# A change to a kernel

A Trainium2 kernel in raw Bass. Each change is traced through the code before it is run; then its result is given, and at the end why.

## The inputs

From the reference program:

~~~python
kernel_name = 'mk_lm_tower_d1_tok_ids256_r4_10e1e6'
~~~

The reference program's inputs, by name, type and shape:

~~~text
x: int32 [16, 512]
itok_BS_0_23: int32 [16, 512]
itok_BS_0_11: int32 [16, 512]
itok_BS_0_30: int32 [16, 512]
L0_tok_hw: float32 [4, 3]
L0_tok_ph: float32 [4, 3]
L0_tok_W1: float32 [24, 128]
L0_tok_b1: float32 [128]
L0_tok_W2: float32 [128, 64]
L0_tok_b2: float32 [64]
L0_tok_gamma: float32 [64]
L0_tok_beta: float32 [64]
L0_tok_Wres: float32 [24, 64]
L0_tok_bres: float32 [64]
L0_attn_Wq: float32 [512, 64]
L0_attn_Wk: float32 [64, 64]
L0_attn_Wv: float32 [64, 64]
L0_attn_Wo: float32 [64, 512]
L0_ffn_router_w1: float32 [64, 32]
L0_ffn_router_b1: float32 [32]
L0_ffn_router_w2: float32 [32, 6]
L0_ffn_router_b2: float32 [6]
L0_ffn_expert_w1: float32 [6, 64, 64]
L0_ffn_expert_b1: float32 [6, 64]
L0_ffn_expert_w2: float32 [6, 64, 64]
L0_ffn_expert_b2: float32 [6, 64]
L0_ffn_expert_w3: float32 [6, 64, 64]
L0_ffn_expert_b3: float32 [6, 64]
~~~

## The kernel

This version passes the check below. Parts that the changes do not touch are left out, as marked.

~~~python
import math
from contextlib import ExitStack
import numpy as np
import concourse.bass as bass
from concourse import mybir
B, S, C = 16, 512, 64
HEADS, KD = 8, 64
NE = 6
EP = NE // 2
HARM, PERIODS = 3, (7.0, 24.0, 12.0, 1.0)
FD = 2 * HARM * len(PERIODS)
FR = FD + 1
PAIRS = B // 2
TOK = 2 * S
HP = 2 * HEADS
HH = HP // 2
SLOTS = 4 * HP
PV_AT, MT_AT, TURN_AT = 13, 19, 22
GROUPS = 4
GCOL = B * S // GROUPS
LN_EPS = 1e-5
SCORE_SCALE = float(np.float32(1.0) / np.sqrt(KD // HEADS).astype(np.float32))
LAYOUT, WIDTH = {}, 0
for _name, _w in (("wv", 128), ("rw1", 128), ("e1", EP * 128), ("fourier", 7), ("wq", HEADS * 128),
                  ("wk", 128), ("wo", 4 * C), ("w1", 128), ("wres", 128), ("w2", C), ("gamma", C),
                  ("beta", C), ("rw2", NE), ("rb1", 1), ("e1b", EP), ("e2", EP * 128), ("e2b", EP),
                  ("e3", EP * 128), ("e3b", NE * C), ("ident", 128), ("rank", NE)):
    LAYOUT[_name] = (WIDTH, WIDTH + _w)
    WIDTH += _w
SPLIT = LAYOUT["e1"][1]
EARLY = LAYOUT["wq"][0]
P_H1, P_TOK, P_LNA, P_LNA2, P_LNB, P_LNB2 = (0, 2), (4, 6), 7, 10, 18, 21
P_T, P_V = (25, 27), (29, 31)
F_FIN, F_LN, F_LN2, F_T, F_R, F_L = 16, 17, 21, (25, 27), (29, 31), 33
F_GATE = 35
F_H1 = {(0, 0): 35, (0, 1): 36, (0, 2): 38, (1, 0): 43, (1, 1): 45, (1, 2): 46}
F_H2 = {(0, 0): 39, (0, 1): 41, (0, 2): 42, (1, 0): 48, (1, 1): 49, (1, 2): 51}
F_Y = (44, 46, 48, 50, 53, 55, 57, 59)
def tower(nc, ids, consts, out):
    F32, F32R, I32 = mybir.dt.float32, mybir.dt.float32r, mybir.dt.int32
    ALU, ACT, AX = mybir.AluOpType, mybir.ActivationFunctionType, mybir.AxisListType
    feat_dram = nc.dram_tensor("feat_scratch", (GROUPS, FR, GCOL), F32, kind="Internal").ap()
    ctx = ExitStack()
    with ctx:
        def sb(name, shape, dt=F32):
            return ctx.enter_context(nc.sbuf_tensor(name, shape, dt))
        def pb(name):
            return ctx.enter_context(nc.psum_tensor(name, [128, 512], F32))
        def sem(name):
            return ctx.enter_context(nc.semaphore(name))
        cst = sb("cst", [128, WIDTH])
        def k(name):
            return cst[:, LAYOUT[name][0]:LAYOUT[name][1]]
# ... lines 54 to 73 left out
        woz = sb("woz", [128, 2, 8, C])
        mt = sb("mt", [128, S])
        m = sb("m", [128, 2, 2, 4, HEADS, C])
        flat = m[:, :, :, :, :, :].rearrange("q a b j n c -> q (a b j n c)")
# ... lines 78 to 80 left out
        x2 = sb("x2", [128, 8, 2, C])
        xh = sb("xh", [128, TOK], F32R)
        xl = sb("xl", [128, TOK], F32R)
        rh = sb("rh", [128, TOK])
        gt = sb("gt", [128, 9, 8, NE])
        gs = sb("gs", [128, 10, 8])
        e1t = sb("e1t", [128, EP, S])
        e2t = sb("e2t", [128, EP, TOK])
        y = sb("y", [128, 2, NE, C])
# ... lines 90 to 92 left out
        m_bank, g_bank, r_bank, f_bank = pb("m_bank"), pb("g_bank"), pb("r_bank"), pb("f_bank")
# ... lines 94 to 97 left out
        (score, maxed, expd, rzd, wozd, pvd, mtd, turned_ps, mevd, gps, ghi, glo) = [
            sem(x) for x in ("score", "maxed", "expd", "rzd", "wozd", "pvd", "mtd", "turned_ps", "mevd", "gps", "ghi", "glo")]
        (h1_ps, h1_sb, tok_ps, tok_sb, h_sb, t_ps, kh_sb, kl_sb, v_ps, v_sb) = [
            sem(x) for x in ("h1_ps", "h1_sb", "tok_ps", "tok_sb", "h_sb", "t_ps", "kh_sb", "kl_sb", "v_ps", "v_sb")]
        ln_dve = [sem(f"ln_dve{n}") for n in range(3)]
        ln_pool = [sem(f"ln_pool{n}") for n in range(3)]
        (fin_ps, hatt_sb, x2t_ps, xh_sb, xl_sb, rh_ps, rh_sb, l_ps, gate, gate_act) = [
            sem(x) for x in ("fin_ps", "hatt_sb", "x2t_ps", "xh_sb", "xl_sb", "rh_ps", "rh_sb", "l_ps", "gate", "gate_act")]
        (e1_ps, e1_sb, e2_ps, e2_sb, y_ps, y_sb, y_pool, gated) = [
            sem(x) for x in ("e1_ps", "e1_sb", "e2_ps", "e2_sb", "y_ps", "y_sb", "y_pool", "gated")]
        LN_DVE, LN_POOL = 4, (6, 5, 5)
        GATE = 22
        def wait(eng, s, value):
            if isinstance(value, int) and value <= 0:
                return
            eng.wait_ge(s, value)
        block = ctx.enter_context(nc.Block())
        @block.sync
        def _(sp):
            sp.dma_start(ids_sb[:, :], ids).then_inc(load_ids, 16)
            sp.dma_start(cst[:, 0:EARLY], consts[:, 0:EARLY]).then_inc(load_cst, 16)
            sp.dma_start(cst[:, EARLY:], consts[:, EARLY:]).then_inc(load_cst2, 16)
            sp.wait_ge(feats, 1)
            for q in range(GROUPS):
                sp.dma_start(feat_dram[q, :, :], ang[32 * q:32 * q + FR, :]).then_inc(stored, 16)
            sp.wait_ge(stored, 16 * GROUPS)
            sp.wait_ge(feat_zero, 1)
            def fetch(i, grp, half):
                wait(sp, tok_ps, 2 * i)
                sp.dma_start(feat[0:FR, :], feat_dram[grp, :, half * TOK:(half + 1) * TOK]).then_inc(feat_in, 16)
            def store(i):
                sp.wait_ge(y_pool, 40 * i + 40)
                for b2 in range(2):
                    dst = out[2 * i + b2, :, :].rearrange("(h d) c -> d h c", d=KD)
                    sp.dma_start(dst, o[64 * b2:64 * b2 + 64, :, :]).then_inc(stored, 16)
            fetch(0, 0, 0)
            fetch(1, 0, 1)
            fetch(2, 1, 0)
            with sp.Fori(1, PAIRS - 3, 2) as i:
                fetch(i + 2, (i + 1) // 2, 1)
                store(i - 1)
                fetch(i + 3, (i + 3) // 2, 0)
                store(i)
            fetch(PAIRS - 1, GROUPS - 1, 1)
            for n in range(PAIRS - 4, PAIRS):
                store(n)
            sp.wait_ge(stored, 16 * GROUPS + 32 * PAIRS)
        @block.tensor
        def _(pe):
            wsl = {"wv": wsp[:, LAYOUT["wv"][0]:LAYOUT["wv"][1]],
                   "rw1": wsp[:, LAYOUT["rw1"][0]:LAYOUT["rw1"][1]],
                   "e1": wsp[:, LAYOUT["e1"][0]:LAYOUT["e1"][1]]}
            def both(dst, weights, high, low):
                pe.matmul(dst, weights, high, start=True, stop=False)
                return pe.matmul(dst, weights, low, start=False, stop=True)
            def scores(i, par, c):
                n, mm = c // 4, c % 4
                if mm == 0:
                    pe.wait_ge(glo, HP * i + n + 1)
                wait(pe, expd, SLOTS * i + c - 3)
                both(s_bank[mm][:, :], g[:, n % 2, mm * 128:(mm + 1) * 128],
                     kh[:, par, n // HEADS, :], kl[:, par, n // HEADS, :]).then_inc(score, 1)
            def queries(i, par, n):
                wait(pe, glo, HP * i + n)
                if n % 2 == 1:
                    wait(pe, mevd, HH * i + (n - 5) // 2)
                if n == 0:
                    wait(pe, kl_sb, 4 * i + 4)
                both(g_bank[:, :], qk[:, n % HEADS, :], kh[:, par, n // HEADS, :],
                     kl[:, par, n // HEADS, :]).then_inc(gps, 1)
            def pv(i, a, mm):
                if mm == 0:
                    pe.wait_ge(wozd, 2 * (HH * i + a) + 2)
                    wait(pe, mtd, HH * i + a)
                for hh in range(2):
                    last = pe.matmul(m_bank[64 * hh:64 * hh + 64, :], woz[:, a % 2, 4 * hh + mm, :],
                                     p[:, 8 * (a % 2) + 4 * hh + mm, :], start=(mm == 0), stop=(mm == 3))
                last.then_inc(pvd, 1)
            def turn(i, a, latest):
                pe.wait_ge(mtd, HH * i + a + 1)
                pe.wait_ge(glo, latest)
                for jj in range(4):
                    last = pe.transpose(g_bank[:, jj * 128:(jj + 1) * 128], mt[:, jj * 128:(jj + 1) * 128], k("ident"))
                last.then_inc(turned_ps, 1)
            def prep(kk, par, slot):
                for c in range(2):
                    if slot == P_H1[c]:
                        if c == 0:
                            pe.wait_ge(feat_in, 16 * kk + 16)
                        else:
                            pe.wait_ge(h1_sb, 2 * kk + 1)
                        pe.matmul(r_bank[:, :], k("w1"), feat[:, c * S:(c + 1) * S], start=True,
                                  stop=True).then_inc(h1_ps, 1)
                    if slot == P_TOK[c]:
                        pe.wait_ge(h1_sb, 2 * kk + 2)
                        if c:
                            pe.wait_ge(tok_sb, 2 * kk + 1)
                        for t in range(4):
                            cols = slice((4 * c + t) * 128, (4 * c + t + 1) * 128)
                            pe.matmul(r_bank[:, t * 128:(t + 1) * 128], feat[:, cols], k("wres"), start=True,
                                      stop=False, skip_group_check=True)
                            last = pe.matmul(r_bank[:, t * 128:t * 128 + C], h1t[:, cols], k("w2"), start=False,
                                             stop=True, skip_group_check=True)
                        last.then_inc(tok_ps, 1)
                    if slot == P_T[c]:
                        if c == 0:
                            pe.wait_ge(ln_pool[1], 5 * kk + 5)
                        else:
                            pe.wait_ge(kl_sb, 4 * kk + 2)
                        for t in range(4):
                            src = xn[:, 4 * c + t, :, :].rearrange("q a c -> q (a c)")
                            last = pe.transpose(r_bank[:, t * 128:(t + 1) * 128], src, k("ident"))
                        last.then_inc(t_ps, 1)
                    if slot == P_V[c]:
                        if c == 0:
                            pe.wait_ge(kl_sb, 4 * kk + 4)
                        else:
                            pe.wait_ge(v_sb, 4 * kk + 2)
                        def by_value_row(x):
                            return x[:, par, c, :].rearrange("q (a b) -> q b a", a=8)
                        both(r_bank[:, :], wsl["wv"], by_value_row(kh), by_value_row(kl)).then_inc(v_ps, 1)
            def ffn(i, par, slot):
                if slot == F_FIN:
                    pe.wait_ge(mevd, HH * i + HH)
                    for jj in range(4):
                        for b2 in range(2):
                            last = pe.matmul(f_bank[64 * b2:64 * b2 + 64, :], v[:, par, b2, jj, :],
                                             m[:, par, b2, jj, :, :], start=(jj == 0), stop=(jj == 3))
                    last.then_inc(fin_ps, 1)
                for c in range(2):
                    if slot == F_T[c]:
                        if c == 0:
                            pe.wait_ge(ln_pool[2], 5 * i + 5)
                        else:
                            pe.wait_ge(xl_sb, 2 * i + 1)
                        for t in range(4):
                            src = x2[:, 4 * c + t, :, :].rearrange("q a c -> q (a c)")
                            last = pe.transpose(f_bank[:, t * 128:(t + 1) * 128], src, k("ident"))
                        last.then_inc(x2t_ps, 1)
                    if slot == F_R[c]:
                        pe.wait_ge(xl_sb, 2 * i + 2)
                        if c:
                            pe.wait_ge(rh_sb, 2 * i + 1)
                        both(f_bank[:, :], wsl["rw1"], xh[:, c * S:(c + 1) * S],
                             xl[:, c * S:(c + 1) * S]).then_inc(rh_ps, 1)
                if slot == F_L:
                    pe.wait_ge(rh_sb, 2 * i + 2)
                    for t in range(8):
                        last = pe.matmul(f_bank[:, t * NE:(t + 1) * NE], rh[:, t * 128:(t + 1) * 128], k("rw2"),
                                         start=True, stop=True)
                    last.then_inc(l_ps, 1)
                for c in range(2):
                    for e in range(EP):
                        if slot == F_H1[c, e]:
                            if c == 0 and e == 0:
                                pe.wait_ge(gate, GATE * i + 2)
                            elif e:
                                pe.wait_ge(e1_sb, 6 * i + 3 * c + e)
                            else:
                                pe.wait_ge(e2_sb, 6 * i + 3)
                            both(f_bank[:, :], wsl["e1"][:, e * 128:(e + 1) * 128], xh[:, c * S:(c + 1) * S],
                                 xl[:, c * S:(c + 1) * S]).then_inc(e1_ps, 1)
                        if slot == F_H2[c, e]:
                            if e == 0:
                                pe.wait_ge(e1_sb, 6 * i + 3 * c + 3)
                            else:
                                pe.wait_ge(e2_sb, 6 * i + 3 * c + e)
                            pe.matmul(f_bank[:, :], k("e2")[:, e * 128:(e + 1) * 128], e1t[:, e, :], start=True,
                                      stop=True).then_inc(e2_ps, 1)
            def ffn_out(i, slot, prepped):
                for t in range(8):
                    if slot == F_Y[t]:
                        if t == 0:
                            if prepped:
                                pe.wait_ge(v_sb, 4 * (i + 2) + 4)
                            else:
                                wait(pe, y_sb, 8 * i)
                        else:
                            pe.wait_ge(y_sb, 8 * i + t)
                        if t % 4 == 0:
                            pe.wait_ge(e2_sb, 6 * i + 3 * (t // 4) + 3)
                        for e in range(EP):
                            last = pe.matmul(r_bank[:, e * 128:(e + 1) * 128], e2t[:, e, t * 128:(t + 1) * 128],
                                             k("e3")[:, e * 128:(e + 1) * 128], start=True, stop=True)
                        last.then_inc(y_ps, 1)
            def body(i, par, prev, nxt):
                for slot in range(SLOTS):
                    scores(i, par, slot)
                    if slot % 4 == 0 and (slot + 4 < SLOTS or nxt):
                        if slot + 4 < SLOTS:
                            queries(i, par, slot // 4 + 1)
                        else:
                            queries(i + 1, 1 - par, 0)
                    if slot % 2 == PV_AT % 2:
                        if slot >= PV_AT:
                            pv(i, (slot - PV_AT) // 8, (SLOTS + slot - PV_AT) % 8 // 2)
                        elif prev:
                            pv(i - 1, (SLOTS + slot - PV_AT) // 8, (SLOTS + slot - PV_AT) % 8 // 2)
                    if slot % 8 == TURN_AT % 8:
                        latest = HP * i + min(slot // 4 + 2, HP + nxt)
                        if slot >= TURN_AT:
                            turn(i, (slot - TURN_AT) // 8, latest)
                        elif prev:
                            turn(i - 1, (SLOTS + slot - TURN_AT) // 8, latest)
                    if nxt:
                        prep(i + 1, 1 - par, slot)
                    if prev:
                        ffn(i - 1, 1 - par, slot)
                        ffn_out(i - 1, slot, nxt)
            pe.wait_ge(load_cst, 16)
            pe.wait_ge(load_cst2, 16)
            for n in range(HEADS):
                pe.matmul(s_bank[n // 4][:, (n % 4) * 128:(n % 4 + 1) * 128], k("wq")[:, n * 128:(n + 1) * 128],
                          k("wk"), start=True, stop=True).then_inc(qk_ps, 1)
            pe.wait_ge(wsplit, 2)
            for slot in range(P_V[1] + 1):
                prep(0, 0, slot)
            pe.wait_ge(qk_lo, 2)
            queries(0, 0, 0)
            body(0, 0, False, True)
            with pe.Fori(1, PAIRS - 1, 2) as i:
                body(i, 1, True, True)
                body(i + 1, 0, True, True)
            body(PAIRS - 1, 1, True, False)
            for slot in range(SLOTS):
                if slot < PV_AT and slot % 2 == PV_AT % 2:
                    pv(PAIRS - 1, (SLOTS + slot - PV_AT) // 8, (SLOTS + slot - PV_AT) % 8 // 2)
                if slot < TURN_AT and slot % 8 == TURN_AT % 8:
                    turn(PAIRS - 1, (SLOTS + slot - TURN_AT) // 8, HP * PAIRS)
                ffn(PAIRS - 1, 1, slot)
                ffn_out(PAIRS - 1, slot, False)
        @block.scalar
        def _(act):
            def exps(i, c):
                act.wait_ge(maxed, SLOTS * i + c + 1)
                wait(act, pvd, 4 * (HH * i + c // 8 - 2) + c % 4 + 1)
                nc.scalar.activation(p[:, c % 16, :], s_bank[c % 4][:, :], ACT.Exp, bias=nmax[:, c % 16:c % 16 + 1],
                                     accum_out=z[:, c // 8 % 2, c % 8:c % 8 + 1]).then_inc(expd, 1)
            def queries_high(i, n):
                act.wait_ge(gps, HP * i + n + 1)
                nc.scalar.copy(g[:, n % 2, :], g_bank[:, :]).then_inc(ghi, 1)
            def copy_mt(i, a):
                act.wait_ge(pvd, 4 * (HH * i + a) + 4)
                nc.scalar.copy(mt[:, :], m_bank[:, :]).then_inc(mtd, 1)
            def copy_m(i, par, a):
                act.wait_ge(turned_ps, HH * i + a + 1)
                nc.scalar.copy(m[:, par, a // 4, :, 2 * (a % 4):2 * (a % 4) + 2, :].rearrange("q j n c -> q j (n c)"),
                               g_bank[:, :].rearrange("q (j c) -> q j c", j=4)).then_inc(mevd, 1)
            def head_pairs(i, par, slot, inner, prev):
                if slot % 8 == MT_AT % 8:
                    if slot >= MT_AT:
                        if inner:
                            copy_mt(i, (slot - MT_AT) // 8)
                    elif prev:
                        copy_mt(i - 1, (SLOTS + slot - MT_AT) // 8)
                if slot % 8 == TURN_AT % 8:
                    if slot >= TURN_AT:
                        if inner:
                            copy_m(i, par, (slot - TURN_AT) // 8)
                    elif prev:
                        copy_m(i - 1, 1 - par, (SLOTS + slot - TURN_AT) // 8)
            def prep(kk, par, slot):
                for c in range(2):
                    if slot == P_H1[c]:
                        act.wait_ge(h1_ps, 2 * kk + c + 1)
                        nc.scalar.activation(h1t[:, c * S:(c + 1) * S], r_bank[:, :], ACT.Relu).then_inc(h1_sb, 1)
                    if slot == P_T[c]:
                        act.wait_ge(t_ps, 2 * kk + c + 1)
                        for b2 in range(2):
                            nc.scalar.copy(keys(kh, par, b2, c), turned(b2)).then_inc(kh_sb, 1)
                    if slot == P_V[c]:
                        act.wait_ge(v_ps, 2 * kk + c + 1)
                        src = r_bank[:, :].rearrange("q (a b d) -> q a b d", b=2, d=C)
                        nc.scalar.copy(v[0:64, par, c, :, :], src[0:64, :, 0, :]).then_inc(v_sb, 1)
                        nc.scalar.copy(v[64:128, par, c, :, :], src[64:128, :, 1, :]).then_inc(v_sb, 1)
            def ffn(i, slot):
                for c in range(2):
                    if slot == F_T[c]:
                        act.wait_ge(x2t_ps, 2 * i + c + 1)
                        nc.scalar.copy(xh[:, c * S:(c + 1) * S], f_bank[:, :]).then_inc(xh_sb, 1)
                    if slot == F_R[c]:
                        act.wait_ge(rh_ps, 2 * i + c + 1)
                        nc.scalar.activation(rh[:, c * S:(c + 1) * S], f_bank[:, :], ACT.Relu,
                                             bias=k("rb1")).then_inc(rh_sb, 1)
                    for e in range(EP):
                        if slot == F_H1[c, e]:
                            act.wait_ge(e1_ps, 6 * i + 3 * c + e + 1)
                            nc.scalar.activation(e1t[:, e, :], f_bank[:, :], ACT.Relu,
                                                 bias=k("e1b")[:, e:e + 1]).then_inc(e1_sb, 1)
                if slot == F_GATE:
                    act.wait_ge(gate, GATE * i + 2)
                    nc.scalar.activation(gt[:, 1, :, :], gt[:, 0, :, :], ACT.Exp).then_inc(gate_act, 1)
                if slot == F_GATE + 5:
                    act.wait_ge(gate, GATE * i + 16)
                    nc.scalar.activation(gs[:, 7, :], gs[:, 6, :], ACT.Exp).then_inc(gate_act, 1)
            def body(i, par, prev, nxt):
                for slot in range(SLOTS):
                    exps(i, slot)
                    if slot % 4 == 0:
                        if slot + 4 < SLOTS:
                            queries_high(i, slot // 4 + 1)
                        elif nxt:
                            queries_high(i + 1, 0)
                    head_pairs(i, par, slot, True, prev)
                    if nxt:
                        prep(i + 1, 1 - par, slot)
                    if prev:
                        ffn(i - 1, slot)
            def keys(t, par, b2, c):
                return t[:, par, b2, :].rearrange("q (d hh) -> q d hh", d=8)[:, :, 32 * c:32 * c + 32].rearrange(
                    "q d (h e) -> q d h e", h=4)
            def turned(b2):
                return r_bank[:, :].rearrange("q (h b e d) -> q b d h e", h=4, b=2, e=8)[:, b2, :, :, :]
            act.wait_ge(angle, 9)
            nc.scalar.activation(turns[:, :], ang[:, :], ACT.Sin).then_inc(sine, 1)
            for q in range(2):
                act.wait_ge(qk_ps, 4 * q + 4)
                nc.scalar.activation(qk[:, 4 * q:4 * q + 4, :], s_bank[q][:, :].rearrange("q (n c) -> q n c", n=4),
                                     ACT.Copy, scale=SCORE_SCALE).then_inc(qk_hi, 1)
            for slot in range(P_V[1] + 2):
                prep(0, 0, slot)
            queries_high(0, 0)
            body(0, 0, False, True)
            with act.Fori(1, PAIRS - 1, 2) as i:
                body(i, 1, True, True)
                body(i + 1, 0, True, True)
            body(PAIRS - 1, 1, True, False)
            for slot in range(SLOTS):
                head_pairs(PAIRS, 0, slot, False, True)
                ffn(PAIRS - 1, slot)
        @block.vector
        def _(dve):
            def maxima(i, c):
                dve.wait_ge(score, SLOTS * i + c + 1)
                nc.vector.tensor_reduce(nmax[:, c % 16:c % 16 + 1], s_bank[c % 4][:, :], AX.X, ALU.max,
                                        negate=True).then_inc(maxed, 1)
            def queries_low(i, n):
                dve.wait_ge(ghi, HP * i + n + 1)
                nc.vector.tensor_tensor(g[64:128, n % 2, :], g_bank[64:128, :], g[64:128, n % 2, :].bitcast(F32),
                                        ALU.subtract).then_inc(glo, 1)
            def recip_sums(i, a):
                dve.wait_ge(expd, SLOTS * i + 8 * a + 8)
                nc.vector.reciprocal(rz[:, a % 2, :], z[:, a % 2, :]).then_inc(rzd, 1)
            def mean(n, i, x):
                nc.vector.tensor_reduce(st[n][:, 0, :], x, AX.X, ALU.add).then_inc(ln_dve[n], 1)
                dve.wait_ge(ln_dve[n], LN_DVE * i + 1)
                nc.vector.tensor_scalar(st[n][:, 1, :], st[n][:, 0, :], -1.0 / C, None,
                                        ALU.mult).then_inc(ln_dve[n], 1)
            def rstd(n, i):
                dve.wait_ge(ln_pool[n], LN_POOL[n] * i + 2)
                nc.vector.tensor_reduce(st[n][:, 2, :], sq[n][:, :, :], AX.X, ALU.add).then_inc(ln_dve[n], 1)
                dve.wait_ge(ln_dve[n], LN_DVE * i + 3)
                nc.vector.tensor_scalar(st[n][:, 3, :], st[n][:, 2, :], 1.0 / C, LN_EPS, ALU.mult,
                                        ALU.add).then_inc(ln_dve[n], 1)
            def keys(t, par, b2, c):
                return t[:, par, b2, :].rearrange("q (d hh) -> q d hh", d=8)[:, :, 32 * c:32 * c + 32].rearrange(
                    "q d (h e) -> q d h e", h=4)
            def turned(b2):
                return r_bank[:, :].rearrange("q (h b e d) -> q b d h e", h=4, b=2, e=8)[:, b2, :, :, :]
            def prep(kk, par, slot):
                for c in range(2):
                    if slot == P_TOK[c]:
                        dve.wait_ge(tok_ps, 2 * kk + c + 1)
                        nc.vector.tensor_copy(tok[:, 4 * c:4 * c + 4, :],
                                              r_bank[:, :].rearrange("q (t c) -> q t c", t=4)).then_inc(tok_sb, 1)
                    if slot == P_T[c]:
                        for b2 in range(2):
                            dve.wait_ge(kh_sb, 4 * kk + 2 * c + 2)
                            nc.vector.tensor_tensor(keys(kl, par, b2, c), turned(b2),
                                                    keys(kh, par, b2, c).bitcast(F32),
                                                    ALU.subtract).then_inc(kl_sb, 1)
                if slot == P_LNA:
                    dve.wait_ge(tok_sb, 2 * kk + 2)
                    mean(0, kk, tok[:, :, 0:C])
                if slot == P_LNA2:
                    rstd(0, kk)
                if slot == P_LNB:
                    dve.wait_ge(ln_pool[0], 6 * kk + 6)
                    nc.vector.scalar_tensor_tensor(out=h[:, par, :, :], in0=tok[:, :, C:], scalar=0.1,
                                                   in1=xc[0][:, :, :], op0=ALU.mult, op1=ALU.add).then_inc(h_sb, 1)
                    dve.wait_ge(h_sb, kk + 1)
                    mean(1, kk, h[:, par, :, :])
                if slot == P_LNB2:
                    rstd(1, kk)
            def bcast(x):
                return x.unsqueeze(2).to_broadcast([128, 8, NE])
            def gating(i, part):
                base = GATE * i
                def done(n, ins):
                    ins.then_inc(gate, 1)
                def after(n):
                    dve.wait_ge(gate, base + n)
                rank = k("rank").unsqueeze(1).to_broadcast([128, 8, NE])
                logits = f_bank[:, 0:8 * NE].rearrange("q (t e) -> q t e", t=8)
                G, V = (lambda n: gt[:, n, :, :]), (lambda n: gs[:, n, :])
                tt, red = nc.vector.tensor_tensor, nc.vector.tensor_reduce
                if part == 0:
                    dve.wait_ge(l_ps, i + 1)
# ... lines 496 to 530 left out
                if part == 5:
                    after(15)
                    done(17, tt(G(7), G(6), bcast(V(8)), ALU.is_equal))
                    dve.wait_ge(gate_act, 2 * i + 2)
                    done(18, nc.vector.tensor_scalar(V(9), V(7), 1.0, None, ALU.add))
                    after(18)
                    done(19, nc.vector.reciprocal(V(0), V(9)))
                    after(19)
                    done(20, tt(V(1), V(7), V(0), ALU.mult))
                if part == 6:
                    after(20)
                    tt(G(0), G(4), bcast(V(0)), ALU.mult).then_inc(gate, 1)
                    tt(G(1), G(7), bcast(V(1)), ALU.mult).then_inc(gate, 1)
                    after(22)
                    tt(G(8), G(0), G(1), ALU.add).then_inc(gated, 1)
            def ffn(i, par, slot):
                if slot == F_LN:
                    dve.wait_ge(fin_ps, i + 1)
                    nc.vector.tensor_tensor(hatt[:, :, :], h[:, par, :, :],
                                            f_bank[:, :].rearrange("q (t c) -> q t c", t=8),
                                            ALU.add).then_inc(hatt_sb, 1)
                    dve.wait_ge(hatt_sb, i + 1)
                    mean(2, i, hatt[:, :, :])
                if slot == F_LN2:
                    rstd(2, i)
                for c in range(2):
                    if slot == F_T[c]:
                        dve.wait_ge(xh_sb, 2 * i + c + 1)
                        nc.vector.tensor_tensor(xl[:, c * S:(c + 1) * S], f_bank[:, :],
                                                xh[:, c * S:(c + 1) * S].bitcast(F32),
                                                ALU.subtract).then_inc(xl_sb, 1)
                    for e in range(EP):
                        if slot == F_H2[c, e]:
                            dve.wait_ge(e2_ps, 6 * i + 3 * c + e + 1)
                            nc.vector.tensor_scalar(e2t[:, e, c * S:(c + 1) * S], f_bank[:, :],
                                                    k("e2b")[:, e:e + 1], 0.0, ALU.add, ALU.max).then_inc(e2_sb, 1)
                if slot == F_L + 1:
                    gating(i, 0)
                for part in range(1, 7):
                    if slot == F_GATE + part + (part > 4):
                        gating(i, part)
                for t in range(8):
                    if slot == F_Y[t]:
                        dve.wait_ge(y_ps, 8 * i + t + 1)
                        if t >= 2:
                            dve.wait_ge(y_pool, 40 * i + 5 * t - 5)
                        nc.vector.tensor_tensor(y[:, t % 2, :, :].rearrange("q e c -> q (e c)"), r_bank[:, 0:NE * C],
                                                k("e3b"), ALU.add).then_inc(y_sb, 1)
            def body(i, par, prev, nxt):
                for slot in range(SLOTS):
                    maxima(i, slot)
                    if slot % 4 == 1:
                        if slot + 4 < SLOTS:
                            queries_low(i, slot // 4 + 1)
                        elif nxt:
                            queries_low(i + 1, 0)
                    if slot % 8 == 1:
                        if slot >= 8:
                            recip_sums(i, slot // 8 - 1)
                        elif prev:
                            recip_sums(i - 1, HH - 1)
                    if nxt:
                        prep(i + 1, 1 - par, slot)
                    if prev:
                        ffn(i - 1, 1 - par, slot)
            def four(n):
                return cst[:, LAYOUT["fourier"][0] + n:LAYOUT["fourier"][0] + n + 1]
            period, harm, phase, quarter, shift, amp, one = (four(n) for n in range(7))
            two_pi = float(np.float32(2.0 * math.pi))
# ... lines 600 to 606 left out
            A, T = ang[:, :], turns[:, :]
            ts, stt = nc.vector.tensor_scalar, nc.vector.scalar_tensor_tensor
            nc.vector.memset(feat[:, :], 0.0).then_inc(feat_zero, 1)
            nc.vector.reciprocal(per_turn[:, :], period).then_inc(inverse, 1)
            dve.wait_ge(inverse, 1)
            ts(A, ids_sb[:, :], two_pi, per_turn[:, 0:1], ALU.mult, ALU.mult).then_inc(angle, 1)
# ... lines 613 to 624 left out
            ts(A, A, -pi, None, ALU.max).then_inc(angle, 1)
            nc.vector.tensor_copy(wsp[:, :], cst[:, 0:SPLIT]).then_inc(wsplit, 1)
            dve.wait_ge(wsplit, 1)
            nc.vector.tensor_tensor(wsp[64:128, :], cst[64:128, 0:SPLIT], wsp[64:128, :].bitcast(F32),
                                    ALU.subtract).then_inc(wsplit, 1)
            dve.wait_ge(sine, 1)
            ts(A, T, amp, one, ALU.mult, ALU.add).then_inc(feats, 1)
            for q in range(2):
                dve.wait_ge(qk_hi, q + 1)
                stt(out=qk[64:128, 4 * q:4 * q + 4, :].rearrange("q n c -> q (n c)"), in0=s_bank[q][64:128, :],
                    scalar=SCORE_SCALE, in1=qk[64:128, 4 * q:4 * q + 4, :].rearrange("q n c -> q (n c)").bitcast(F32),
                    op0=ALU.mult, op1=ALU.subtract).then_inc(qk_lo, 1)
            for slot in range(P_V[1] + 2):
                prep(0, 0, slot)
            queries_low(0, 0)
            body(0, 0, False, True)
            with dve.Fori(1, PAIRS - 1, 2) as i:
                body(i, 1, True, True)
                body(i + 1, 0, True, True)
            body(PAIRS - 1, 1, True, False)
            for slot in range(SLOTS):
                if slot == 1:
                    recip_sums(PAIRS - 1, HH - 1)
                ffn(PAIRS - 1, 1, slot)
        @block.gpsimd
        def _(pool):
            def over_sums(i, a):
                pool.wait_ge(rzd, HH * i + a + 1)
                for hh in range(2):
                    nc.gpsimd.tensor_tensor(woz[:, a % 2, 4 * hh:4 * hh + 4, :],
                                            k("wo").rearrange("q (m c) -> q m c", m=4),
                                            rz[:, a % 2, 4 * hh:4 * hh + 4].unsqueeze(2).to_broadcast([128, 4, C]),
                                            ALU.mult).then_inc(wozd, 1)
            def wide(x):
                return x.unsqueeze(2).to_broadcast([128, 8, C])
            def centre(n, i, x):
                pool.wait_ge(ln_dve[n], LN_DVE * i + 2)
                nc.gpsimd.tensor_tensor(xc[n][:, :, :], x, wide(st[n][:, 1, :]), ALU.add).then_inc(ln_pool[n], 1)
                pool.wait_ge(ln_pool[n], LN_POOL[n] * i + 1)
                nc.gpsimd.tensor_tensor(sq[n][:, :, :], xc[n][:, :, :], xc[n][:, :, :],
                                        ALU.mult).then_inc(ln_pool[n], 1)
            def normalise(n, i, *dsts):
                pool.wait_ge(ln_dve[n], LN_DVE * i + 4)
                nc.gpsimd.tensor_tensor(st[n][:, 4, :], st[n][:, 3, :], power[:, :], ALU.pow).then_inc(ln_pool[n], 1)
                pool.wait_ge(ln_pool[n], LN_POOL[n] * i + 3)
                for dst in dsts:
                    nc.gpsimd.tensor_tensor(dst, xc[n][:, :, :], wide(st[n][:, 4, :]),
                                            ALU.mult).then_inc(ln_pool[n], 1)
            def prep(kk, par, slot):
                if slot == P_LNA:
                    centre(0, kk, tok[:, :, 0:C])
                if slot == P_LNA2:
                    normalise(0, kk, xc[0][:, :, :])
                    pool.wait_ge(ln_pool[0], 6 * kk + 4)
                    for n, (w, op) in enumerate((("gamma", ALU.mult), ("beta", ALU.add))):
                        nc.gpsimd.tensor_tensor(xc[0][:, :, :], xc[0][:, :, :],
                                                k(w).unsqueeze(1).to_broadcast([128, 8, C]), op).then_inc(ln_pool[0], 1)
                        if n == 0:
                            pool.wait_ge(ln_pool[0], 6 * kk + 5)
                if slot == P_LNB:
                    centre(1, kk, h[:, par, :, :])
                if slot == P_LNB2:
                    normalise(1, kk, xn[:, :, 0, :], xn[:, :, 1, :])
            def ffn(i, slot):
                if slot == F_LN:
                    centre(2, i, hatt[:, :, :])
                if slot == F_LN2:
                    normalise(2, i, x2[:, :, 0, :], x2[:, :, 1, :])
                for t in range(8):
                    if slot == F_Y[t]:
                        base = 40 * i + 5 * t
                        if t == 0:
                            pool.wait_ge(gated, i + 1)
                            pool.wait_ge(stored, 16 * GROUPS + 32 * i)
                        pool.wait_ge(y_sb, 8 * i + t + 1)
                        yt, s2 = y[:, t % 2, :, :], ys[:, t % 2, :, :]
                        tt = nc.gpsimd.tensor_tensor
                        tt(yt, yt, gt[:, 8, t, :].unsqueeze(2).to_broadcast([128, NE, C]),
                           ALU.mult).then_inc(y_pool, 1)
                        pool.wait_ge(y_pool, base + 1)
                        tt(s2[:, 0:3, :], yt[:, 0:3, :], yt[:, 3:6, :], ALU.add).then_inc(y_pool, 1)
                        pool.wait_ge(y_pool, base + 2)
                        tt(s2[:, 3, :], s2[:, 0, :], s2[:, 1, :], ALU.add).then_inc(y_pool, 1)
                        tt(s2[:, 2, :], s2[:, 2, :], hatt[:, t, :], ALU.add).then_inc(y_pool, 1)
                        pool.wait_ge(y_pool, base + 4)
                        tt(o[:, t, :], s2[:, 2, :], s2[:, 3, :], ALU.add).then_inc(y_pool, 1)
            def body(i, par, prev, nxt):
                for slot in range(SLOTS):
                    if slot % 8 == 1:
                        if slot >= 8:
                            over_sums(i, slot // 8 - 1)
                        elif prev:
                            over_sums(i - 1, HH - 1)
                    if nxt:
                        prep(i + 1, 1 - par, slot)
                    if prev:
                        ffn(i - 1, slot)
# ... lines 722 to 735 left out
def laid_out(x):
    w = {n[3:]: np.asarray(a) for n, a in x.items() if n.startswith("L0_")}
    def rows(a):
        a = np.asarray(a, np.float32)
        a = a.reshape(a.shape[0], -1)
        return np.concatenate([a, np.zeros((128 - a.shape[0], a.shape[1]), np.float32)], 0)
    def every_row(a):
        return np.repeat(a.reshape(1, -1), 128, 0)
    def diagonal(a):
        d = np.zeros((EP, 2, a.shape[1], 2, a.shape[2]), np.float32)
        for e in range(2):
            d[:, e, :, e, :] = a[e::2]
        return d.transpose(1, 2, 0, 3, 4).reshape(2 * a.shape[1], -1)
    def cols(a):
        return a.reshape(EP, 2 * C).T
    parts = {}
    parts["wv"] = np.tile(w["attn_Wv"].T, (2, 2))
    r1 = np.tile(w["ffn_router_w1"], (2, 1))
    parts["rw1"] = np.concatenate([r1, np.zeros((128, 128 - r1.shape[1]), np.float32)], 1)
    parts["e1"] = np.tile(w["ffn_expert_w1"].transpose(1, 0, 2).reshape(C, -1), (2, 1))
    wq = w["attn_Wq"].reshape(HEADS, KD, C).transpose(1, 0, 2)
    parts["wq"] = rows(np.concatenate([wq, wq], 2))
    parts["wk"] = rows(np.tile(w["attn_Wk"], (1, 2)))
# ... lines 759 to 779 left out
    f[:FD, 1] = np.tile(np.repeat(np.arange(1, HARM + 1, dtype=np.float32), 2), n)
    f[:FD, 2] = np.repeat(w["tok_ph"].reshape(-1), 2)
    f[:FD, 3] = np.tile(np.array([0.0, 0.25], np.float32), n * HARM)
    f[:FD, 4] = np.tile(np.array([0.0, math.pi / 2], np.float32), n * HARM)
    f[:FD, 5] = np.repeat(w["tok_hw"].reshape(-1), 2)
    f[FD, 6] = 1.0
    parts["fourier"] = np.tile(f, (GROUPS, 1))
# ... lines 787 to 794 left out
def kernel(**inputs):
    import concourse.bacc as bacc
    from concourse.bass_utils import run_bass_kernel_spmd
    ids, consts = laid_out(inputs)
    nc = bacc.Bacc("TRN2", target_bir_lowering=False, num_devices=1)
    ids_d = nc.dram_tensor("ids", ids.shape, mybir.dt.from_np(ids.dtype), kind="ExternalInput").ap()
    cst_d = nc.dram_tensor("consts", consts.shape, mybir.dt.float32, kind="ExternalInput").ap()
    out_d = nc.dram_tensor("tower_out", (B, S, C), mybir.dt.float32, kind="ExternalOutput").ap()
    tower(nc, ids_d, cst_d, out_d)
    r = run_bass_kernel_spmd(nc, [{"ids": ids, "consts": consts}], core_ids=[0])
    return r.results[0]["tower_out"]
~~~

## The check

Each version is built for the chip and then run in the instruction-level simulator with its race detector on. The run must end, and the outputs must be finite and agree with the reference within bounds. A version can fail by a data race, a semaphore race, a deadlock, NaN or inf, wrong values, a read of memory that it has not written, or a refusal by the build. The simulator fills memory that was never written with NaN and refuses most reads of bytes that still belong to an earlier tile.

## Change 1, to the kernel above

~~~diff
--- before.py
+++ after.py
@@ -15,7 +15,7 @@
 HP = 2 * HEADS
 HH = HP // 2
 SLOTS = 4 * HP
-PV_AT, MT_AT, TURN_AT = 13, 19, 22
+PV_AT, MT_AT, TURN_AT = 12, 18, 23
 GROUPS = 4
 GCOL = B * S // GROUPS
 LN_EPS = 1e-5
@@ -29,13 +29,13 @@
     WIDTH += _w
 SPLIT = LAYOUT["e1"][1]
 EARLY = LAYOUT["wq"][0]
-P_H1, P_TOK, P_LNA, P_LNA2, P_LNB, P_LNB2 = (0, 2), (4, 6), 7, 10, 18, 21
-P_T, P_V = (25, 27), (29, 31)
+P_H1, P_TOK, P_LNA, P_LNA2, P_LNB, P_LNB2 = (2, 4), (6, 8), 9, 12, 20, 24
+P_T, P_V = (28, 30), (32, 33)
 F_FIN, F_LN, F_LN2, F_T, F_R, F_L = 16, 17, 21, (25, 27), (29, 31), 33
 F_GATE = 35
-F_H1 = {(0, 0): 35, (0, 1): 36, (0, 2): 38, (1, 0): 43, (1, 1): 45, (1, 2): 46}
-F_H2 = {(0, 0): 39, (0, 1): 41, (0, 2): 42, (1, 0): 48, (1, 1): 49, (1, 2): 51}
-F_Y = (44, 46, 48, 50, 53, 55, 57, 59)
+F_H1 = {(0, 0): 35, (0, 1): 37, (0, 2): 39, (1, 0): 41, (1, 1): 43, (1, 2): 45}
+F_H2 = {(0, 0): 38, (0, 1): 40, (0, 2): 42, (1, 0): 44, (1, 1): 46, (1, 2): 48}
+F_Y = (47, 49, 51, 53, 55, 57, 59, 61)
 def tower(nc, ids, consts, out):
     F32, F32R, I32 = mybir.dt.float32, mybir.dt.float32r, mybir.dt.int32
     ALU, ACT, AX = mybir.AluOpType, mybir.ActivationFunctionType, mybir.AxisListType
@@ -216,7 +216,7 @@
                         def by_value_row(x):
                             return x[:, par, c, :].rearrange("q (a b) -> q b a", a=8)
                         both(r_bank[:, :], wsl["wv"], by_value_row(kh), by_value_row(kl)).then_inc(v_ps, 1)
-            def ffn(i, par, slot):
+            def ffn(i, par, slot, prepped):
                 if slot == F_FIN:
                     pe.wait_ge(mevd, HH * i + HH)
                     for jj in range(4):
@@ -249,29 +249,25 @@
                 for c in range(2):
                     for e in range(EP):
                         if slot == F_H1[c, e]:
-                            if c == 0 and e == 0:
-                                pe.wait_ge(gate, GATE * i + 2)
-                            elif e:
+                            if c or e:
                                 pe.wait_ge(e1_sb, 6 * i + 3 * c + e)
-                            else:
-                                pe.wait_ge(e2_sb, 6 * i + 3)
-                            both(f_bank[:, :], wsl["e1"][:, e * 128:(e + 1) * 128], xh[:, c * S:(c + 1) * S],
+                            elif prepped:
+                                pe.wait_ge(v_sb, 4 * (i + 2) + 4)
+                            both(r_bank[:, :], wsl["e1"][:, e * 128:(e + 1) * 128], xh[:, c * S:(c + 1) * S],
                                  xl[:, c * S:(c + 1) * S]).then_inc(e1_ps, 1)
                         if slot == F_H2[c, e]:
-                            if e == 0:
-                                pe.wait_ge(e1_sb, 6 * i + 3 * c + 3)
+                            pe.wait_ge(e1_sb, 6 * i + 3 * c + e + 1)
+                            if c or e:
+                                pe.wait_ge(e2_sb, 6 * i + 3 * c + e)
                             else:
-                                pe.wait_ge(e2_sb, 6 * i + 3 * c + e)
+                                pe.wait_ge(gate, GATE * i + 2)
                             pe.matmul(f_bank[:, :], k("e2")[:, e * 128:(e + 1) * 128], e1t[:, e, :], start=True,
                                       stop=True).then_inc(e2_ps, 1)
-            def ffn_out(i, slot, prepped):
+            def ffn_out(i, slot):
                 for t in range(8):
                     if slot == F_Y[t]:
                         if t == 0:
-                            if prepped:
-                                pe.wait_ge(v_sb, 4 * (i + 2) + 4)
-                            else:
-                                wait(pe, y_sb, 8 * i)
+                            pe.wait_ge(e1_sb, 6 * i + 6)
                         else:
                             pe.wait_ge(y_sb, 8 * i + t)
                         if t % 4 == 0:
@@ -283,7 +279,7 @@
             def body(i, par, prev, nxt):
                 for slot in range(SLOTS):
                     scores(i, par, slot)
-                    if slot % 4 == 0 and (slot + 4 < SLOTS or nxt):
+                    if slot % 4 == 1 and (slot + 4 < SLOTS or nxt):
                         if slot + 4 < SLOTS:
                             queries(i, par, slot // 4 + 1)
                         else:
@@ -302,8 +298,8 @@
                     if nxt:
                         prep(i + 1, 1 - par, slot)
                     if prev:
-                        ffn(i - 1, 1 - par, slot)
-                        ffn_out(i - 1, slot, nxt)
+                        ffn(i - 1, 1 - par, slot, nxt)
+                        ffn_out(i - 1, slot)
             pe.wait_ge(load_cst, 16)
             pe.wait_ge(load_cst2, 16)
             for n in range(HEADS):
@@ -324,8 +320,8 @@
                     pv(PAIRS - 1, (SLOTS + slot - PV_AT) // 8, (SLOTS + slot - PV_AT) % 8 // 2)
                 if slot < TURN_AT and slot % 8 == TURN_AT % 8:
                     turn(PAIRS - 1, (SLOTS + slot - TURN_AT) // 8, HP * PAIRS)
-                ffn(PAIRS - 1, 1, slot)
-                ffn_out(PAIRS - 1, slot, False)
+                ffn(PAIRS - 1, 1, slot, False)
+                ffn_out(PAIRS - 1, slot)
         @block.scalar
         def _(act):
             def exps(i, c):
@@ -336,20 +332,11 @@
             def queries_high(i, n):
                 act.wait_ge(gps, HP * i + n + 1)
                 nc.scalar.copy(g[:, n % 2, :], g_bank[:, :]).then_inc(ghi, 1)
-            def copy_mt(i, a):
-                act.wait_ge(pvd, 4 * (HH * i + a) + 4)
-                nc.scalar.copy(mt[:, :], m_bank[:, :]).then_inc(mtd, 1)
             def copy_m(i, par, a):
                 act.wait_ge(turned_ps, HH * i + a + 1)
                 nc.scalar.copy(m[:, par, a // 4, :, 2 * (a % 4):2 * (a % 4) + 2, :].rearrange("q j n c -> q j (n c)"),
                                g_bank[:, :].rearrange("q (j c) -> q j c", j=4)).then_inc(mevd, 1)
             def head_pairs(i, par, slot, inner, prev):
-                if slot % 8 == MT_AT % 8:
-                    if slot >= MT_AT:
-                        if inner:
-                            copy_mt(i, (slot - MT_AT) // 8)
-                    elif prev:
-                        copy_mt(i - 1, (SLOTS + slot - MT_AT) // 8)
                 if slot % 8 == TURN_AT % 8:
                     if slot >= TURN_AT:
                         if inner:
@@ -382,7 +369,7 @@
                     for e in range(EP):
                         if slot == F_H1[c, e]:
                             act.wait_ge(e1_ps, 6 * i + 3 * c + e + 1)
-                            nc.scalar.activation(e1t[:, e, :], f_bank[:, :], ACT.Relu,
+                            nc.scalar.activation(e1t[:, e, :], r_bank[:, :], ACT.Relu,
                                                  bias=k("e1b")[:, e:e + 1]).then_inc(e1_sb, 1)
                 if slot == F_GATE:
                     act.wait_ge(gate, GATE * i + 2)
@@ -393,7 +380,7 @@
             def body(i, par, prev, nxt):
                 for slot in range(SLOTS):
                     exps(i, slot)
-                    if slot % 4 == 0:
+                    if slot % 4 == 1:
                         if slot + 4 < SLOTS:
                             queries_high(i, slot // 4 + 1)
                         elif nxt:
@@ -438,6 +425,9 @@
             def recip_sums(i, a):
                 dve.wait_ge(expd, SLOTS * i + 8 * a + 8)
                 nc.vector.reciprocal(rz[:, a % 2, :], z[:, a % 2, :]).then_inc(rzd, 1)
+            def copy_mt(i, a):
+                dve.wait_ge(pvd, 4 * (HH * i + a) + 4)
+                nc.vector.tensor_copy(mt[:, :], m_bank[:, :]).then_inc(mtd, 1)
             def mean(n, i, x):
                 nc.vector.tensor_reduce(st[n][:, 0, :], x, AX.X, ALU.add).then_inc(ln_dve[n], 1)
                 dve.wait_ge(ln_dve[n], LN_DVE * i + 1)
@@ -579,11 +569,16 @@
             def body(i, par, prev, nxt):
                 for slot in range(SLOTS):
                     maxima(i, slot)
-                    if slot % 4 == 1:
+                    if slot % 4 == 2:
                         if slot + 4 < SLOTS:
                             queries_low(i, slot // 4 + 1)
                         elif nxt:
                             queries_low(i + 1, 0)
+                    if slot % 8 == MT_AT % 8:
+                        if slot >= MT_AT:
+                            copy_mt(i, (slot - MT_AT) // 8)
+                        elif prev:
+                            copy_mt(i - 1, (SLOTS + slot - MT_AT) // 8)
                     if slot % 8 == 1:
                         if slot >= 8:
                             recip_sums(i, slot // 8 - 1)
@@ -645,6 +640,8 @@
             for slot in range(SLOTS):
                 if slot == 1:
                     recip_sums(PAIRS - 1, HH - 1)
+                if slot < MT_AT and slot % 8 == MT_AT % 8:
+                    copy_mt(PAIRS - 1, (SLOTS + slot - MT_AT) // 8)
                 ffn(PAIRS - 1, 1, slot)
         @block.gpsimd
         def _(pool):
~~~

### Trace

1. The diff, in order.
 - `PV_AT, MT_AT, TURN_AT` become 12, 18, 23 (m_bank, `mt`, g_bank).
 - `P_*`, `F_H1`, `F_H2`, `F_Y` move slots (r_bank, f_bank).
 - PE `ffn` gains `prepped`. H1 now targets r_bank, and the waits of H1 and H2 change.
 - `ffn_out` t=0 waits on `e1_sb` instead of `v_sb`/`y_sb`.
 - PE and ACT queries move to slot%4==1, and the DVE low half to slot%4==2 (g_bank, `g`).
 - `copy_mt` moves from ACT to DVE, with calls in the DVE body and tail (`mtd`).
 - The ACT expert Relu reads r_bank.

2. The pv sequence. Slot 12 gives a=0, mm=(64+0)%8//2=0; slots 14, 16, 18 give mm=1, 2, 3. `copy_mt(i,0)` on DVE at slot 18 waits `pvd` 8*4i+4, raised by the slot-18 pv. The next pv, slot 20, waits `mtd` HH*i+1, so m_bank has one user at a time. In a following body, slots 0 and 2 give a=6 mm=2, 3, and slots 4..10 give a=7. DVE `copy_mt` prev: slot 2 gives (64+2-18)//8=6, slot 10 gives 7. The tail condition `slot < MT_AT and slot % 8 == 2` yields exactly slots 2 and 10. Inner slots 18..58 give a=0..5. Each pair has eight copies.

3. `mt` lost an ordering: ACT used to wait `turned_ps` in `copy_m` before its own next `copy_mt`. Can DVE overwrite `mt` while turn(a-1) reads it? turn(a-1) is on PE at slot 15+8a; the last pv of a is at slot 18+8a, later on PE. DVE waits for that pv's `pvd`. The Trainium skill's TensorE page says matmuls start and complete in program order, and a transpose is a matmul there. Thus `dve.wait_ge(pvd, 4 * (HH * i + a) + 4)` also covers the turn's read. Slots 7 and 10 across the body edge, and in the tail, keep that order. The operand is legal: DVE reads fp32 PSUM and writes fp32 SBUF.

4. g_bank. Turn at slot 23 has latest=min(5+2,17)=7. PE slot 21 issued query n=6, ACT copies it at 21, DVE subtracts at 22, giving `glo` 7. Slot 25 issues n=7, waiting `mevd` (7-5)//2=1, the copy_m of that turn. Slot 63: a=5, latest 17; query (i+1,0) went out at slot 61, low half at 62. With nxt False, latest is 16, supplied by n=15 at slot 57. Slot 7: a=6, latest 3, n=2 at slot 5. Slot 9: n=3 waits HH*i-1, which is a=6 of the previous pair. Slot 15: a=7, latest 5, n=4 at 13; slot 17, n=5 waits HH*i. Slot 1, n=1 waits HH*i-2, a=5. Every turn is released before the following query.

5. `g` halves: query n at slot 4n-3 follows the scores of group n-2 on PE, whose completion `gps` implies. Score 4n waits `glo` n+1, from DVE slot 4n-2, which needs no score beyond 4n-2. No cycle.

6. `p` reuse: exp c waits pv of group c//8-2, mm=c%4. With c=8q+k those pvs sit at slots 8q-4, 8q-2, 8q, 8q+2; k=3 needs slot 8q+2, before slot c. Pair 1, c=0 waits 4*6+1=25, a=6 mm=0. `woz` rewriting stays behind `expd`, whose exp c=8a+7 waited the last pv of a-2.

7. r_bank inside a body: prep H1 2, 4; TOK 6, 8; T 28, 30; V 32, 33; expert H1 35..45; Y 47..61. H1(0,0) waits `v_sb` 4(i+2)+4, both halves of V c=1, for prep index body+1 = i+2. Later H1 waits `e1_sb` equal to its index: (1,0) waits 3, (1,2) waits 5. Y t=0 waits `e1_sb` 6i+6, draining (1,2). Y t>0 waits `y_sb`.

8. Is the last Y read (DVE slot 61) ordered before the next body's prep H1 at slot 2, which waits only `feat_in`? PE score 0 waits `glo` HP*(i+1)+1, raised by DVE `queries_low` at slot 62, behind Y t=7. DVE is strict FIFO on the skill's PSUM page; its VectorE page warns that bare adjacency does not make a write visible to the next op, but here it is a read finishing before a later op's completion increment. Closed by that increment.

9. The unprepped cases drop `wait(pe, y_sb, 8 * i)`. In body(PAIRS-1) the previous body had nxt True, so slot 62 again covers it. In the tail there is no score; PE's F_T[1] and F_R wait `xl_sb` up to 2i+2, raised by DVE tail slots 25 and 27, after Y t=7. H1 at 35 follows. H1's need for `xl` is met by the same wait.

10. f_bank: H2(0,0) at slot 38 now carries `gate` 2, the release that formerly guarded H1's overwrite. `gating` is partly left out; this condition is the one the logits consumer already offered. H2 k waits `e2_sb` k and `e1_sb` k+1. F_FIN of the next pair follows Y t=4, which waited `e2_sb` 6i+6.

11. `e1t[:, e]`: ACT overwrites it for c=1 after H1 at 41, 43, 45; its readers H2(0,e) are at 38, 40, 42, earlier on PE, hence complete when `e1_ps` rises. For the next pair, H1(0,e) follows H2(1,e). `e2t`: H2(1,2) at 48 writes columns 512 on, while Y t=0 at 47 reads columns 0..127.

12. Later Y slots bring pool reads of `hatt` to slot 61. The DVE rewrite at slot 17 waits `fin_ps`, which needs `mevd` HH*i+HH, thus `wozd` of a=7 from pool slot 1, after the pool's Y. That also covers `y` and gt[8]. h[1-par]: F_LN reads it at 17, LNB rewrites it at 20, same engine, with a wait between them.

13. Deadlock trial. Slot 12 pv needs pool slot 9, which needs DVE recip at 9, placed before LNA. LNA2 12, LNB 20, LNB2 24: DVE waits pool slots 9, 12, 20, all earlier. PE T at 28 needs pool 24; F_T 25 needs pool 21. FIN 16 needs ACT 15. ACT slot 35 needs PE H1, then gate 2 from DVE 34. ACT 40 needs gate 16, with gating part 4 at DVE 39; DVE 41 needs ACT 40. H2 at 40 needs ACT 37 and DVE 38. DVE `copy_mt` at 18, 26, 34, 42 waits PE in its own slot, and PE reaches that pv on earlier DVE work only. Y t=2 at DVE 51 needs the pool's t=0 at 47, whose `stored` wait is on earlier stores; SP's fetches still wait for a prior prep. No cycle.

14. Prologues: PE range(34), ACT and DVE range(35) cover P_V[1]=33. The pool's prologue and tail are left out, so its coverage of P_LNB2=24 cannot be read.

15. Nothing printed yields a fault. The riskiest new access is the DVE write of `mt` against the PE turn, closed by the `pvd` wait plus in-order matmul completion; next is H1 in r_bank after Y, closed by `glo` and, in the tail, `xl_sb`. A pass is expected; the residue is in the unprinted pool lines.

Verdict before the run: it passes the check (chance of passing: 90 in 100).

### Result

The version failed with a data race.

~~~text
PsumBankConflict: PSUM bank conflict (core 0): PE WRITE(g_bank) and the earlier Activation READ(g_bank) both use PSUM bank 5, partitions 0-31, and nothing orders them: the earlier instruction is Activation instruction #869 and engine PE is only synchronized with Activation instructions through #868.
Prior Instruction I-4559 : ACT TensorCopy wait:S[turned_ps]>=62 out=[dt.float32@m_set+6272:[[8192, 128], [512, 4], [1, 128]]] in=[dt.float32@g_bank_set:[[512, 128], [1, 512]]]  update:S[mevd]++1
Current Instruction I-2745 :  PE Matmult wait:S[glo]>=128 out=[dt.float32@g_bank_set:[[512, 128], [1, 128]]] in=[dt.float32@cst_set+3668:[[3802, 128], [1, 128]], dt.float32@mt_set:[[512, 128], [1, 128]]] start_tensor_calc=True stop_tensor_calc=True is_transpose=True tile_size=(128, 128) tile_position=(0, 0) 
~~~

## Trying a fix

Activation's read waits `turned_ps` 62 = 8·7+5+1, so it is `copy_m` of pair 7, a=5, at slot 63. PE's write waits `glo` 128, the tail's `HP * PAIRS`; it is `turn` of a=6 at tail slot 7. Before the change, `mtd` came from ACT, whose `copy_mt` of a=6 followed that `copy_m`, so `mtd` also released g_bank. Moving `copy_mt` to DVE cut this edge. Inside bodies the odd query after each turn waits `mevd`; the tail has no queries, a case step 4 omits. Turn a=7 has the same gap against `copy_m` a=6. A repair can give both turns the preceding copy's `mevd`, HH*i+a. Putting it in `turn` states the bank's reuse rule once, and keeps `copy_mt` on DVE.

~~~diff
--- before.py
+++ after.py
@@ -176,4 +176,5 @@
             def turn(i, a, latest):
                 pe.wait_ge(mtd, HH * i + a + 1)
+                wait(pe, mevd, HH * i + a)
                 pe.wait_ge(glo, latest)
                 for jj in range(4):
~~~

Turns a=6 and a=7 now wait `mevd` 62 and 63, each raised by the copy that reads the bank before them. Pair 0, a=0 skips the wait as zero; elsewhere the count belongs to an ACT copy eight slots earlier, so no cycle appears. The next `mevd` increment follows the new turn through `turned_ps`, so the semaphore stays ordered. The remaining risk is a later fault in the tail's expert or pool work that this conflict hid. Chance of passing: 88 in 100.

The patched version passed the check.

The pass confirms that the tail's turns lacked the `mevd` wait; the patched version was not run on a chip. The patch cures the fault and gives up no part of the change. "Inside bodies the odd query after each turn" is too wide: turn a=5 of the last body, at slot 63, has none after it. In bodies, the odd query before each turn already asks for the same count, so the wait could also stand in the tail loop alone.

## Why change 1 failed

The rule is in the Trainium skill's PSUM page: a TensorE write and a ScalarE read of one bank and quadrant must be kept apart. `glo` could not do that in the tail, since n=15 had already raised it to 128 at DVE slot 58. A chip could raise PSUM_COLLISION or return wrong data if the two accesses overlap.

The trace in hindsight. Step 4 went wrong: "Every turn is released before the following query." It paired each turn with the next query and assumed that a query always separates two turns. The printed tail calls `turn(PAIRS - 1, ...)` at slots 7 and 15 with no `queries` call, and the last `mevd` wait before them, in n=15, asks only for 61 (a=4). Asking which wait tells PE, before the turn at tail slot 7, that `copy_m` a=5 is finished would have found none; the patched version supplies it.

Step 3 noticed that ACT's `copy_m` no longer precedes `copy_mt`, but followed this only for `mt`, not for g_bank. Step 15's "Nothing printed yields a fault" falls with it. The slot and semaphore numbers of step 4 itself recount correctly, as do those of steps 2 and 6.

To carry over. When a copy that raises a semaphore moves to another engine, list what its waiters had learned about the old engine's earlier instructions, and check each reuse of a bank or buffer again, especially in the tail, where the queries that carried the other wait are no longer issued.
